# Depthwise convolution, prototype-gated expert mixing, two batch normalisations, residual and relu

A Trainium2 kernel in raw Bass, and a series of changes to it. Each change is traced through the code, then its result is given.

The kernel works in three phases, each a loop whose first two trips and last trip are written out by `staged`. In the first, the tensor engine convolves channel group 0 from `stack` in blocks of 32 channels, the tensor and vector engines share the taps of group 1, the scalar engine copies and measures the results, and the sync engine moves images in and results out to DRAM. In the second, chunks of 512 pixels are normalised, projected, gated by a softmax over prototype distances and mixed from four experts, with GPSIMD computing the low part of each chunk. In the third, the mixed units are scaled, added to x, passed through relu and stored through a ring of four slots. Counting semaphores, one per kind of step or per slot, order every engine and DMA, and the large buffers `xb` and `yb` serve several phases in turn.

## The inputs

The reference program's inputs, by name, type and shape:

~~~text
x: float32 [32, 256, 56, 56]
L0_conv_dw_w: float32 [256, 1, 3, 3]
L0_conv_bn1_scale: float32 [256]
L0_conv_bn1_bias: float32 [256]
L0_conv_proj_w: float32 [64, 256]
L0_conv_proj_b: float32 [64]
L0_conv_prototypes: float32 [4, 64]
L0_conv_gamma: float32 []
L0_conv_expert_w: float32 [4, 256, 256]
L0_conv_bn2_scale: float32 [256]
L0_conv_bn2_bias: float32 [256]
~~~

## The kernel

This version passes the check below.

~~~python
from contextlib import ExitStack
import concourse.bass as bass
from concourse import mybir
fp32 = mybir.dt.float32
f32r = mybir.dt.float32r
ALU = mybir.AluOpType
ACT = mybir.ActivationFunctionType
AX = mybir.AxisListType
N, C, H, W = 32, 256, 56, 56
E, D, COUT = 4, 64, 256
EPS = 1e-5
P = 128
G = C // P
HW = H * W
PIX = N * HW
IMAGES = 2
BLOCKS0 = P // 32
QUARTER = HW // 4
Q_ROWS = H // 4
SUB_ROWS = Q_ROWS // 2
ROWS = 8
PARTS = H // ROWS
TAPS = [(dy, dx) for dy in (-1, 0, 1) for dx in (-1, 0, 1)]
PE_TAPS = [[(0, 0)], [(0, 0), (-1, 0)]]
DVE_TAPS = [[t for t in TAPS if t not in on_pe] for on_pe in PE_TAPS]
MAX_PE_TAPS = max(map(len, PE_TAPS))
HALF = HW // 2
UNITS = N * G
RING = 4
TILES = 4
CH = TILES * P
CHUNKS = PIX // CH
SLOTS = 4
BANK = 512
BLOCKS = COUT // 32
def tap(dy, dx):
    return 3 * (dy + 1) + dx + 1
def span(d, n):
    return max(0, -d), min(n, n - d)
def wait(engine, sem, value):
    if isinstance(value, int) and value <= 0:
        return
    engine.wait_ge(sem, value)
def exists(unit):
    return not isinstance(unit, int) or unit >= 0
def build(nc, x, dw, bn1s, bn1b, projT, projb, proto, protoT, gamma, expT, bn2s, bn2b, out):
    conv = nc.dram_tensor("conv_scratch", (G, P, PIX), fp32, kind="Internal").ap()
    mixd = nc.dram_tensor("mixed_scratch", (G, P, PIX), fp32, kind="Internal").ap()
    x_units = x.rearrange("n (g p) h w -> (n g) p (h w)", g=G)
    out_units = out.rearrange("n (g p) h w -> (n g) p (h w)", g=G)
    conv_images = conv.rearrange("g p (n q) -> g n p q", n=N)
    conv_quarters = conv.rearrange("g (b c) (n a q) -> g n b a c q", c=32, n=N, a=4)
    mix_units = mixd.rearrange("g p (n q) -> n g p q", n=N)
    conv_chunks = conv.rearrange("g p (c q) -> c p g q", q=CH)
    mix_blocks = mixd.rearrange("g (h i) (c a q) -> c a i (g h) q", i=32, a=4, q=P)
    blocks_dram = [nc.dram_tensor(f"block_stats{n}", (P, blocks * 3), fp32, kind="Internal").ap()
                   for n, blocks in enumerate((BLOCKS0, BLOCKS))]
    ctx = ExitStack()
    with ctx:
        def sb(name, shape, dt=fp32):
            return ctx.enter_context(nc.sbuf_tensor(name, shape, dt))
        def sem(name):
            return ctx.enter_context(nc.semaphore(name))
        xb = sb("x_ring", [P, RING, HW])
        yb = sb("conv_ring", [P, RING, HW])
        stack = xb
        conv1, x1 = yb[:, 0:IMAGES], yb[:, IMAGES:2 * IMAGES]
        conv0 = sb("conv_blocks", [P, BLOCKS0, QUARTER])
        stack_w = sb("stack_weights", [P, BLOCKS0, 3, 32])
        stack_taps = sb("stack_taps", [P, BLOCKS0, 3])
        ring = xb[:, :, :].rearrange("p r q -> p (r q)")
        cv = ring[:, 0:SLOTS * G * CH].rearrange("p (s g q) -> p s g q", s=SLOTS, g=G)
        mo = ring[:, SLOTS * G * CH:2 * SLOTS * G * CH].rearrange("p (s b r q) -> p s b r q", s=2, b=BLOCKS, r=2)
        y32 = sb("y_full", [P, 2, G, CH])
        yh = sb("y_high", [P, SLOTS, G, CH], f32r)
        yl = sb("y_low", [P, SLOTS, G, CH], f32r)
        wload = yb[:, 0, 0:G * E * COUT].rearrange("p (k n) -> p k n", k=G)
        pload = yb[:, 1, 0:G * D].rearrange("p (k n) -> p k n", k=G)
        wh = sb("experts_high", [P, G, E * COUT], f32r)
        wl = sb("experts_low", [P, G, E * COUT], f32r)
        proj_for_high = sb("proj_high_low", [P, G, 2 * D], f32r)
        proj_for_low = sb("proj_none_high", [P, G, 2 * D], f32r)
        q_cross = sb("q_cross", [D, CH])
        qq = sb("q_and_square", [P, 2, CH])
        to_dist = sb("to_dist", [P, 32])
        logit_rows = sb("logit_rows", [P, 2, P])
        logit_t = sb("logit_pixels", [P, TILES, 32])
        top = sb("top_logit", [P, TILES])
        centered = sb("centered", [P, 2, TILES, E])
        ex = sb("exps", [P, 2, TILES, E])
        total = sb("exp_sum", [P, TILES])
        inv_total = sb("exp_sum_inverse", [P, TILES])
        gate = sb("gates", [P, 2, TILES, E])
        mix = sb("mix_ring", [P, TILES, COUT])
        ident = sb("identity", [P, P])
        diag = sb("tap_diagonals", [P, MAX_PE_TAPS, P])
        taps = sb("taps", [P, 9])
        halves = sb("half_sums", [P, IMAGES, 2, 2])
        image_sum = sb("image_sum", [P, IMAGES])
        minus_mean = sb("image_minus_mean", [P, IMAGES])
        block_sum = sb("block_sum", [P, IMAGES, BLOCKS0])
        block_minus_mean = sb("block_minus_mean", [P, IMAGES, BLOCKS0])
        block_squares = sb("block_squares", [P, IMAGES, BLOCKS0])
        st0 = sb("stats_group0", [P, N // IMAGES, IMAGES, BLOCKS0, 3])
        st1 = sb("stats_group1", [P, N // IMAGES, IMAGES, 3])
        st2 = sb("stats2_now", [P, 2, BLOCKS, 6])
        body_mv = sb("body_mean_var", [P, BLOCKS, 2])
        st2_all = sb("stats2", [P, CHUNKS // SLOTS, BLOCKS, 3])
        block_mv = sb("block_mean_var", [P, BLOCKS, 2])
        block_st = sb("block_stats_out", [P, BLOCKS, 3])
        channel_st = sb("channel_stats", [P, G, 4, 3])
        bnp = sb("bn_params", [P, 4, G])
        mv = sb("mean_var", [P, G, 2])
        var_eps, root_of = sb("var_eps", [P, G]), sb("root_of_var", [P, G])
        inverse, newton = sb("inverse_root", [P, G]), sb("newton", [P, G])
        aff = sb("bn_affine", [P, 2, 2, G])
        qb = sb("proj_bias", [P, 1])
        gam = sb("gamma_signs", [P, 3])
        pro = sb("prototypes", [P, D])
        prosq = sb("prototypes_sq", [P, D])
        pn2 = sb("prototype_norms", [P, 2])
        banks = [ctx.enter_context(nc.psum_tensor(f"bank{i}", [P, BANK], fp32)) for i in range(8)]
        expert_ps = [(banks[0], banks[1]), (banks[2], banks[3])]
        q_ps = banks[4]
        params = sem("params_loaded")
        ident_cleared, ident_ready = sem("ident_cleared"), sem("ident_ready")
        cleared, norms_ready, weights_ready = sem("cleared"), sem("norms_ready"), sem("weights_ready")
        stack_cleared = sem("stack_cleared")
        stack_in = [sem(f"stack_loaded{b}") for b in range(BLOCKS0)]
        x1_in = [sem(f"x1_loaded{m}") for m in range(IMAGES)]
        stack_done, stack_copied = sem("stack_done"), sem("stack_copied")
        block_summed, block_mean, block_squared = sem("block_summed"), sem("block_mean"), sem("block_squared")
        blocks_kept = sem("blocks_kept")
        conv0_out = [sem(f"conv0_stored{b}") for b in range(BLOCKS0)]
        conv1_out = [sem(f"conv1_stored{m}") for m in range(IMAGES)]
        setup, norm_step = sem("setup_steps"), sem("norm_steps")
        tap_added, mean_ready = sem("tap_added"), sem("image_mean_ready")
        image_summed, stats1_kept = sem("image_summed"), sem("stats1_kept")
        junk_written = sem("junk_written")
        body_aggregated, stats2_kept = sem("body_aggregated"), sem("stats2_kept")
        blocks_out, blocks_in, blocks_ready = sem("block_stats_stored"), sem("block_stats_loaded"), sem("block_stats_ready")
        cross_ready, q_ready = sem("q_cross_ready"), sem("q_ready")
        turned, top_ready = sem("logits_turned"), sem("top_ready")
        total_ready, inverse_ready, expert_added = sem("total_ready"), sem("inverse_ready"), sem("expert_added")
        part_done, part_copied = sem("conv_part_done"), sem("conv_part_copied")
        conv_ready = sem("conv_ready")
        var_ready, root_ready, norm_ready = sem("var_ready"), sem("root_ready"), sem("norm_ready")
        conv_in = [sem(f"conv_loaded{i}") for i in range(SLOTS)]
        y_high, y_low = sem("y_high"), sem("y_low")
        q_done, qq_ready = sem("q_done"), sem("qq_ready")
        dist_done, logits_ready = sem("dist_done"), sem("logits_ready")
        centered_ready, exp_ready, gates_ready = sem("centered_ready"), sem("exp_ready"), sem("gates_ready")
        experts_done, mix_begun, mixed = sem("experts_done"), sem("mix_begun"), sem("mixed")
        transposed, mix_measured = sem("transposed"), sem("mix_measured")
        mix_out = [sem(f"mix_stored{i}") for i in range(SLOTS)]
        x_again = [sem(f"x_reloaded{i}") for i in range(RING)]
        mix_in = [sem(f"mix_reloaded{i}") for i in range(RING)]
        summed, out_ready = sem("residual_added"), sem("out_ready")
        out_stored = [sem(f"out_stored{i}") for i in range(RING)]
        block = ctx.enter_context(nc.Block())
        ITS1, ITS2, ITS3 = N // IMAGES, CHUNKS // SLOTS, UNITS // RING
        N_PARAM_DMAS = 17
        def staged(engine, its, body):
            body(0, False)
            body(1, False)
            with engine.Fori(2, its - 1) as it:
                body(it, False)
            body(its - 1, True)
        def i_bank(b, half):
            return 2 * (b % 2) + half
        @block.sync
        def _(sp):
            with nc.allow_non_contiguous_dma(reason="small parameters, once"):
                sp.dma_start(taps[:, :], dw[P:C, :]).then_inc(params, 16)
                for d in range(3):
                    sp.dma_start(stack_taps[32 * d:32 * d + 32],
                                 dw[0:P, 3 * d:3 * d + 3].rearrange("(b c) t -> c b t", c=32)).then_inc(params, 16)
                sp.dma_start(gam[:, 0:1], gamma.partition_broadcast(P)).then_inc(params, 16)
                for i, v in enumerate((bn1s, bn1b, bn2s, bn2b)):
                    sp.dma_start(bnp[:, i, :], v.rearrange("(g p) -> p g", g=G)).then_inc(params, 16)
                sp.dma_start(qb[D:P, :], projb.rearrange("(p a) -> p a", a=1)).then_inc(params, 16)
                sp.dma_start(pload, projT.rearrange("(k p) d -> p k d", k=G)).then_inc(params, 16)
                sp.dma_start(wload, expT.rearrange("(k p) n -> p k n", k=G)).then_inc(params, 16)
                sp.wait_ge(cleared, 1)
                sp.dma_start(to_dist[0:D, 0:E], protoT).then_inc(params, 16)
                for j in range(4):
                    sp.dma_start(pro[32 * j:32 * j + E, :], proto).then_inc(params, 16)
            def load_block(n, b):
                for d in range(3):
                    h0, h1 = span(d - 1, H)
                    sp.dma_start(stack[32 * d:32 * d + 32, b, h0 * W:h1 * W],
                                 x_units[n * G, 32 * b:32 * b + 32, (h0 + d - 1) * W:(h1 + d - 1) * W]
                                 ).then_inc(stack_in[b], 16)
            def load_group1(n, m):
                sp.dma_start(x1[:, m, :], x_units[n * G + 1]).then_inc(x1_in[m], 16)
            def store_group1(n, m):
                sp.wait_ge(conv_ready, n + 1)
                sp.dma_start(conv_images[1, n], conv1[:, m, :]).then_inc(conv1_out[m], 16)
            for b in range(BLOCKS0):
                load_block(0, b)
            load_group1(0, 0)
            def body1(it, last):
                for m in range(IMAGES):
                    n = IMAGES * it + m
                    more = not (last and m + 1 >= IMAGES)
                    for b in range(BLOCKS0):
                        sp.wait_ge(stack_copied, 2 * (BLOCKS0 * n + b + 1))
                        for a in range(4):
                            sp.dma_start(conv_quarters[0, n, b, a], conv0[32 * a:32 * a + 32, b, :]
                                         ).then_inc(conv0_out[b], 16)
                        if more:
                            load_block(n + 1, b)
                    if exists(n - 1):
                        store_group1(n - 1, (m - 1) % IMAGES)
                    if more:
                        load_group1(n + 1, (m + 1) % IMAGES)
            staged(sp, ITS1, body1)
            store_group1(N - 1, IMAGES - 1)
            def blocks_to_dram(n, blocks):
                sp.wait_ge(blocks_ready, n + 1)
                sp.dma_start(blocks_dram[n], block_st[:, 0:blocks, :].rearrange("p b s -> p (b s)")
                             ).then_inc(blocks_out, 16)
            def blocks_from_dram(n, blocks):
                sp.wait_ge(blocks_out, 16 * (n + 1))
                with nc.allow_non_contiguous_dma(reason="small, once"):
                    for b in range(blocks):
                        sp.dma_start(channel_st[32 * (b % 4):32 * (b % 4) + 32, b // 4],
                                     blocks_dram[n][:, 3 * b:3 * b + 3].rearrange("(a i) s -> i a s", a=4)
                                     ).then_inc(blocks_in, 16)
            blocks_to_dram(0, BLOCKS0)
            for b in range(BLOCKS0):
                sp.wait_ge(conv0_out[b], 64 * N)
            for m in range(IMAGES):
                sp.wait_ge(conv1_out[m], 16 * ITS1)
            def load_chunk(c, slot):
                sp.dma_start(cv[:, slot], conv_chunks[c]).then_inc(conv_in[slot], 16)
            for c in range(SLOTS - 1):
                load_chunk(c, c)
            blocks_from_dram(0, BLOCKS0)
            def body2(it, last):
                for j in range(SLOTS):
                    c = SLOTS * it + j
                    if not (last and j + SLOTS - 1 >= SLOTS):
                        wait(sp, y_high, c)
                        load_chunk(c + SLOTS - 1, (j + SLOTS - 1) % SLOTS)
                    sp.wait_ge(transposed, TILES * (c + 1))
                    for a in range(4):
                        sp.dma_start(mix_blocks[c, a], mo[32 * a:32 * a + 32, j // 2, :, j % 2]).then_inc(mix_out[j], 16)
            staged(sp, ITS2, body2)
            for j in range(SLOTS):
                sp.wait_ge(mix_out[j], 64 * ITS2)
            sp.wait_ge(mix_measured, CHUNKS)
            blocks_to_dram(1, BLOCKS)
            blocks_from_dram(1, BLOCKS)
            def load_pair(n, g, slot):
                sp.dma_start(xb[:, slot, :], x_units[n * G + g]).then_inc(x_again[slot], 16)
                sp.dma_start(yb[:, slot, :], mix_units[n, g]).then_inc(mix_in[slot], 16)
            for k in range(RING - 1):
                load_pair(k // G, k % G, k)
            def body3(it, last):
                for k in range(RING):
                    u = RING * it + k
                    ahead = k + RING - 1
                    slot = ahead % RING
                    sp.wait_ge(out_ready, u + 1)
                    sp.dma_start(out_units[u], yb[:, k, :]).then_inc(out_stored[k], 16)
                    if not (last and ahead >= RING):
                        wait(sp, out_stored[slot], 16 * (it + ahead // RING))
                        load_pair(2 * it + ahead // G, ahead % G, slot)
            staged(sp, ITS3, body3)
            for k in range(RING):
                sp.wait_ge(out_stored[k], 16 * ITS3)
        @block.gpsimd
        def _(pool):
            nc.gpsimd.memset(ident[:, :], 0.0).then_inc(ident_cleared, 1)
            pool.wait_ge(ident_cleared, 1)
            nc.gpsimd.affine_select(out=ident[:, :], in_=ident[:, :], compare_op=ALU.not_equal, fill=1.0, base=0,
                                    pattern=[[-1, P]], channel_multiplier=1).then_inc(ident_ready, 1)
            def body2(it, last):
                for j in range(SLOTS):
                    c = SLOTS * it + j
                    pool.wait_ge(y_high, c + 1)
                    nc.gpsimd.tensor_tensor(yl[:, j], y32[:, j % 2], yh[:, j].bitcast(fp32),
                                            ALU.subtract).then_inc(y_low, 1)
            staged(pool, ITS2, body2)
        @block.scalar
        def _(act):
            act.wait_ge(params, 16 * N_PARAM_DMAS)
            nc.scalar.activation(prosq[:, :], pro[:, :], ACT.Square, accum_out=pn2[:, 0:1]).then_inc(norms_ready, 1)
            def copy_block(n, it, m, b):
                wait(act, conv0_out[b], 64 * n)
                wait(act, block_squared, BLOCKS0 * (n - 1) + b + 1)
                for s_ in range(2):
                    i = 2 * (BLOCKS0 * n + b) + s_
                    act.wait_ge(stack_done, i + 1)
                    size = SUB_ROWS * W
                    nc.scalar.activation(conv0[:, b, s_ * size:(s_ + 1) * size], banks[i_bank(b, s_)][:, 0:size],
                                         ACT.Copy).then_inc(stack_copied, 1)
            def measure_block(n, m, b):
                i = BLOCKS0 * n + b
                if b == 0:
                    wait(act, blocks_kept, n - 1)
                act.wait_ge(stack_copied, 2 * (i + 1))
                wait(act, block_squared, i)
                nc.scalar.activation(junk0, conv0[:, b, :], ACT.Identity,
                                     accum_out=block_sum[:, m, b:b + 1]).then_inc(block_summed, 1)
                act.wait_ge(block_summed, i + 1)
                nc.scalar.activation(block_minus_mean[:, m, b:b + 1], block_sum[:, m, b:b + 1], ACT.Copy,
                                     scale=-1.0 / QUARTER).then_inc(block_mean, 1)
                act.wait_ge(block_mean, i + 1)
                nc.scalar.activation(junk0, conv0[:, b, :], ACT.Square, bias=block_minus_mean[:, m, b:b + 1],
                                     accum_out=block_squares[:, m, b:b + 1]).then_inc(block_squared, 1)
            def measure_image(n, m):
                act.wait_ge(conv_ready, n + 1)
                wait(act, stats1_kept, n - IMAGES + 1)
                for h in range(2):
                    wait(act, junk_written, 4 * n + h)
                    nc.scalar.activation(junk1, conv1[:, m, h * HALF:(h + 1) * HALF], ACT.Identity,
                                         accum_out=halves[:, m, 0, h:h + 1]).then_inc(junk_written, 1)
                act.wait_ge(junk_written, 4 * n + 2)
                nc.scalar.activation(image_sum[:, m:m + 1], halves[:, m, 0, 0:1], ACT.Identity,
                                     bias=halves[:, m, 0, 1:2]).then_inc(image_summed, 1)
                act.wait_ge(image_summed, n + 1)
                nc.scalar.activation(minus_mean[:, m:m + 1], image_sum[:, m:m + 1], ACT.Copy,
                                     scale=-1.0 / HW).then_inc(mean_ready, 1)
                act.wait_ge(mean_ready, n + 1)
                for h in range(2):
                    wait(act, junk_written, 4 * n + 2 + h)
                    nc.scalar.activation(junk1, conv1[:, m, h * HALF:(h + 1) * HALF], ACT.Square,
                                         bias=minus_mean[:, m:m + 1],
                                         accum_out=halves[:, m, 1, h:h + 1]).then_inc(junk_written, 1)
            def body1(it, last):
                for m in range(IMAGES):
                    n = IMAGES * it + m
                    for b in range(BLOCKS0):
                        copy_block(n, it, m, b)
                        measure_block(n, m, b)
                        if b == 1 and exists(n - IMAGES):
                            measure_image(n - IMAGES, m)
                    wait(act, conv1_out[m], 16 * it)
                    wait(act, junk_written, 4 * (n - 1))
                    for r in range(PARTS):
                        act.wait_ge(part_done, PARTS * n + r + 1)
                        nc.scalar.activation(conv1[:, m, r * ROWS * W:(r + 1) * ROWS * W],
                                             banks[4 + r % 4][:, 0:ROWS * W], ACT.Copy).then_inc(part_copied, 1)
            junk0 = mix[:, :, :].rearrange("p t n -> p (t n)")[:, 0:QUARTER]
            junk1 = y32[:, :, :, :].rearrange("p a g q -> p (a g q)")[:, 0:HALF]
            act.wait_ge(weights_ready, 1)
            staged(act, ITS1, body1)
            for m in range(IMAGES):
                measure_image(N - IMAGES + m, m)
            def root(n):
                act.wait_ge(var_ready, n + 1)
                nc.scalar.activation(root_of[:, :], var_eps[:, :], ACT.Sqrt).then_inc(root_ready, 1)
            root(0)
            act.wait_ge(norm_ready, 1)
            def relu(c, it, j, piece):
                if piece == 0:
                    act.wait_ge(conv_in[j % SLOTS], 16 * (it + 1 + j // SLOTS))
                    wait(act, y_low, c - 1)
                    wait(act, experts_done, 2 * TILES * (c - SLOTS + 1))
                g = piece // 2
                y = (y32[:, j % 2], yh[:, j % SLOTS])[piece % 2]
                done = nc.scalar.activation(y[:, g].rearrange("p (t a i) -> p a t i", t=TILES, i=32),
                                            cv[:, j % SLOTS, g].rearrange("p (a t i) -> p a t i", t=TILES, i=32),
                                            ACT.Relu,
                                            scale=aff[:, 0, 0, g:g + 1], bias=aff[:, 0, 1, g:g + 1])
                if piece == 3:
                    done.then_inc(y_high, 1)
            def cross(c, j):
                act.wait_ge(q_done, c + 1)
                wait(act, q_ready, c)
                nc.scalar.activation(q_cross[:, :], q_ps[D:P, :], ACT.Identity, bias=qb[D:P, :]).then_inc(cross_ready, 1)
            def square(c, j):
                act.wait_ge(q_ready, c + 1)
                nc.scalar.activation(qq[D:P, j % 2], qq[0:D, j % 2], ACT.Square).then_inc(qq_ready, 1)
            def logits(c, j):
                act.wait_ge(dist_done, c + 1)
                wait(act, centered_ready, c - 1)
                nc.scalar.activation(logit_rows[:, j % 2], q_ps[:, 0:P], ACT.Identity,
                                     scale=gam[:, 2:3], bias=pn2[:, 1:2]).then_inc(logits_ready, 1)
            def exps(c, j):
                act.wait_ge(centered_ready, c + 1)
                wait(act, gates_ready, c - 1)
                nc.scalar.activation(ex[:, j % 2], centered[:, j % 2], ACT.Exp).then_inc(exp_ready, 1)
            def begin_mix(c, j, t):
                if t == 0:
                    act.wait_ge(gates_ready, c + 1)
                act.wait_ge(experts_done, 2 * (TILES * c + t) + 1)
                wait(act, transposed, TILES * (c - 1) + t + 1)
                nc.scalar.activation(mix[:, t], expert_ps[t % 2][0][:, 0:COUT], ACT.Copy,
                                     scale=gate[:, j % 2, t, 0:1]).then_inc(mix_begun, 1)
            for c in range(2):
                for piece in range(4):
                    relu(c, 0, c, piece)
            cross(0, 0)
            square(0, 0)
            logits(0, 0)
            exps(0, 0)
            def body2(it, last):
                for j in range(SLOTS):
                    c = SLOTS * it + j
                    more, two_more = not (last and j + 1 >= SLOTS), not (last and j + 2 >= SLOTS)
                    begin_mix(c, j, 0)
                    if more:
                        cross(c + 1, j + 1)
                    if two_more:
                        relu(c + 2, it, j + 2, 0)
                        relu(c + 2, it, j + 2, 1)
                    if more:
                        square(c + 1, j + 1)
                    begin_mix(c, j, 1)
                    if two_more:
                        relu(c + 2, it, j + 2, 2)
                    if more:
                        logits(c + 1, j + 1)
                    begin_mix(c, j, 2)
                    if two_more:
                        relu(c + 2, it, j + 2, 3)
                    if more:
                        exps(c + 1, j + 1)
                    begin_mix(c, j, 3)
            staged(act, ITS2, body2)
            root(1)
            def body3(it, last):
                for k in range(RING):
                    act.wait_ge(summed, RING * it + k + 1)
                    nc.scalar.activation(yb[:, k, :], yb[:, k, :], ACT.Relu,
                                         bias=aff[:, 1, 1, k % G:k % G + 1]).then_inc(out_ready, 1)
            staged(act, ITS3, body3)
        @block.tensor
        def _(pe):
            pe.wait_ge(weights_ready, 1)
            pe.wait_ge(stack_cleared, 1)
            def stacked(n, b, s_):
                i = 2 * (BLOCKS0 * n + b) + s_
                wait(pe, stack_copied, i - 3)
                sums = banks[i_bank(b, s_)][:, 0:SUB_ROWS * W].rearrange("p (h w) -> p h w", w=W)
                image = stack[:, b, :].rearrange("p (h w) -> p h w", w=W)
                for d, dx in enumerate((0, -1, 1)):
                    w0, w1 = span(dx, W)
                    for a in range(4):
                        h0 = a * Q_ROWS + s_ * SUB_ROWS
                        done = nc.tensor.matmul(sums[32 * a:32 * a + 32, :, w0:w1], stack_w[:, b, dx + 1, :],
                                                image[:, h0:h0 + SUB_ROWS, w0 + dx:w1 + dx],
                                                start=d == 0, stop=d == 2)
                done.then_inc(stack_done, 1)
            def diagonal(n, m, r):
                wait(pe, part_copied, PARTS * n + r - 3 if r >= 4 else PARTS * (n - 1) + (r + 5 if r < 3 else 4))
                image = x1[:, m, :].rearrange("p (h w) -> p h w", w=W)
                sums = banks[4 + r % 4][:, 0:ROWS * W].rearrange("p (h w) -> p h w", w=W)
                for i, (dy, dx) in enumerate(PE_TAPS[m]):
                    (h0, h1), (w0, w1) = span(dy, H), span(dx, W)
                    h0, h1 = max(h0, r * ROWS), min(h1, (r + 1) * ROWS)
                    done = nc.tensor.matmul(sums[:, h0 - r * ROWS:h1 - r * ROWS, w0:w1], diag[:, i, :],
                                            image[:, h0 + dy:h1 + dy, w0 + dx:w1 + dx],
                                            start=i == 0, stop=i == len(PE_TAPS[m]) - 1)
                done.then_inc(part_done, 1)
            def body1(it, last):
                for m in range(IMAGES):
                    n = IMAGES * it + m
                    for b in range(BLOCKS0):
                        pe.wait_ge(stack_in[b], 48 * (n + 1))
                        for s_ in range(2):
                            stacked(n, b, s_)
                    pe.wait_ge(x1_in[m], 16 * (it + 1))
                    for r in range(PARTS):
                        diagonal(n, m, r)
            staged(pe, ITS1, body1)
            def project(c, j):
                pe.wait_ge(y_low, c + 1)
                wait(pe, logits_ready, c)
                passes = [(w, y, k) for k in range(G) for w, y in ((proj_for_high, yh), (proj_for_low, yl))]
                for i, (w, y, k) in enumerate(passes):
                    done = nc.tensor.matmul(q_ps[:, :], w[:, k, :], y[:, j % SLOTS, k, :],
                                            start=i == 0, stop=i == len(passes) - 1)
                done.then_inc(q_done, 1)
            def distances(c, j):
                pe.wait_ge(qq_ready, c + 1)
                pixels = qq[:, j % 2, :].rearrange("p (t a i) -> p a t i", t=TILES, i=32)
                for a in range(4):
                    done = nc.tensor.matmul(q_ps[32 * a:32 * a + 32, 0:P], to_dist[:, :], pixels[:, a],
                                            start=True, stop=True)
                done.then_inc(dist_done, 1)
            def experts(c, j, t):
                for half in range(2):
                    if half == 0:
                        wait(pe, expert_added, (E - 2) * (TILES * c + t - 2) + 1)
                    else:
                        wait(pe, mixed, TILES * c + t - 1)
                    passes = [(y, w, k) for k in range(G) for y, w in ((yh, wh), (yh, wl), (yl, wh))]
                    for i, (y, w, k) in enumerate(passes):
                        done = nc.tensor.matmul(expert_ps[t % 2][half][:, :], y[:, j, k, t * P:(t + 1) * P],
                                                w[:, k, half * BANK:(half + 1) * BANK],
                                                start=i == 0, stop=i == len(passes) - 1)
                    done.then_inc(experts_done, 1)
            pe.wait_ge(norm_ready, 1)
            project(0, 0)
            distances(0, 0)
            def body2(it, last):
                for j in range(SLOTS):
                    c = SLOTS * it + j
                    more = not (last and j + 1 >= SLOTS)
                    experts(c, j, 0)
                    if more:
                        project(c + 1, j + 1)
                    experts(c, j, 1)
                    if more:
                        distances(c + 1, j + 1)
                    experts(c, j, 2)
                    experts(c, j, 3)
            staged(pe, ITS2, body2)
        @block.vector
        def _(dve):
            steps = [0]
            def then(instruction):
                instruction.then_inc(setup, 1)
                steps[0] += 1
                dve.wait_ge(setup, steps[0])
            nc.vector.memset(pro[:, :], 0.0)
            then(nc.vector.memset(to_dist[:, :], 0.0))
            nc.vector.memset(to_dist[D:P, 0:E], 1.0).then_inc(cleared, 1)
            nc.vector.memset(stack[0:32, :, 0:W], 0.0)
            nc.vector.memset(stack[64:96, :, HW - W:HW], 0.0)
            nc.vector.memset(stack[96:128, :, :], 0.0).then_inc(stack_cleared, 1)
            dve.wait_ge(params, 16 * N_PARAM_DMAS)
            dve.wait_ge(ident_ready, 1)
            for whole, high, low in ((wload, wh[:, :, :], wl[:, :, :]),
                                     (pload[:, :, 0:D], proj_for_high[:, :, 0:D], proj_for_high[:, :, D:2 * D])):
                then(nc.vector.tensor_copy(high, whole))
                nc.vector.tensor_tensor(low, whole, high.bitcast(fp32), ALU.subtract)
            nc.vector.memset(proj_for_low[:, :, 0:D].bitcast(fp32), 0.0)
            nc.vector.tensor_copy(proj_for_low[:, :, D:2 * D], pload[:, :, 0:D])
            nc.vector.memset(st0[:, :, :, :, 0], float(QUARTER))
            nc.vector.memset(st1[:, :, :, 0], float(HW))
            then(nc.vector.memset(stack_w[:, :, :, :], 0.0))
            nc.vector.tensor_scalar(to_dist[0:D, 0:E], to_dist[0:D, 0:E], -2.0, None, ALU.mult)
            then(nc.vector.tensor_scalar(gam[:, 1:2], gam[:, 0:1], -1.0, None, ALU.mult))
            then(nc.vector.tensor_tensor(gam[:, 2:3], gam[:, 0:1], gam[:, 1:2], ALU.min))
            dve.wait_ge(norms_ready, 1)
            nc.vector.tensor_tensor(pn2[:, 1:2], pn2[:, 0:1], gam[:, 2:3], ALU.mult)
            for d in range(3):
                own = slice(32 * d, 32 * d + 32)
                for b in range(BLOCKS0):
                    for dx in range(3):
                        nc.vector.tensor_scalar(stack_w[own, b, dx, :], ident[own, own],
                                                stack_taps[own, b, dx:dx + 1], None, ALU.mult)
            for i, (dy, dx) in enumerate(max(PE_TAPS, key=len)):
                done = nc.vector.tensor_scalar(diag[:, i, :], ident[:, :], taps[:, tap(dy, dx):tap(dy, dx) + 1],
                                               None, ALU.mult)
            done.then_inc(weights_ready, 1)
            def body1(it, last):
                between = [len(taps_) - 1 for taps_ in DVE_TAPS]
                for m in range(IMAGES):
                    n = IMAGES * it + m
                    dve.wait_ge(part_copied, PARTS * (n + 1))
                    image = x1[:, m, :].rearrange("p (h w) -> p h w", w=W)
                    sums = conv1[:, m, :].rearrange("p (h w) -> p h w", w=W)
                    for i, (dy, dx) in enumerate(DVE_TAPS[m]):
                        if i:
                            dve.wait_ge(tap_added, sum(between) * it + sum(between[:m]) + i)
                        (h0, h1), (w0, w1) = span(dy, H), span(dx, W)
                        onto = sums[:, h0:h1, w0:w1]
                        done = nc.vector.scalar_tensor_tensor(
                            out=onto, in0=image[:, h0 + dy:h1 + dy, w0 + dx:w1 + dx],
                            scalar=taps[:, tap(dy, dx):tap(dy, dx) + 1], in1=onto, op0=ALU.mult, op1=ALU.add)
                        done.then_inc(tap_added if i < between[m] else conv_ready, 1)
                    keep_blocks(n, it, m)
                    if exists(n - IMAGES):
                        keep_image(n - IMAGES, it - 1, m)
            def keep_blocks(n, it, m):
                dve.wait_ge(block_squared, BLOCKS0 * (n + 1))
                nc.vector.tensor_scalar(st0[:, it, m, :, 1], block_minus_mean[:, m, :], -1.0, None, ALU.mult)
                nc.vector.tensor_copy(st0[:, it, m, :, 2], block_squares[:, m, :]).then_inc(blocks_kept, 1)
            def keep_image(n, it, m):
                dve.wait_ge(junk_written, 4 * (n + 1))
                nc.vector.tensor_scalar(st1[:, it, m, 1:2], minus_mean[:, m:m + 1], -1.0, None, ALU.mult)
                nc.vector.tensor_tensor(st1[:, it, m, 2:3], halves[:, m, 1, 0:1], halves[:, m, 1, 1:2],
                                        ALU.add).then_inc(stats1_kept, 1)
            staged(dve, ITS1, body1)
            norm_steps = [0]
            def step(instruction):
                instruction.then_inc(norm_step, 1)
                norm_steps[0] += 1
                dve.wait_ge(norm_step, norm_steps[0])
            def normalise(n):
                nc.vector.tensor_scalar(var_eps[:, :], mv[:, :, 1], EPS, None, ALU.add).then_inc(var_ready, 1)
                dve.wait_ge(root_ready, n + 1)
                step(nc.vector.reciprocal(inverse[:, :], root_of[:, :]))
                step(nc.vector.tensor_tensor(newton[:, :], inverse[:, :], inverse[:, :], ALU.mult))
                step(nc.vector.tensor_tensor(newton[:, :], newton[:, :], var_eps[:, :], ALU.mult))
                step(nc.vector.tensor_scalar(newton[:, :], newton[:, :], -0.5, 1.5, ALU.mult, ALU.add))
                step(nc.vector.tensor_tensor(inverse[:, :], inverse[:, :], newton[:, :], ALU.mult))
                step(nc.vector.tensor_tensor(aff[:, n, 0], inverse[:, :], bnp[:, 2 * n], ALU.mult))
                step(nc.vector.tensor_tensor(newton[:, :], mv[:, :, 0], aff[:, n, 0], ALU.mult))
                nc.vector.tensor_tensor(aff[:, n, 1], bnp[:, 2 * n + 1], newton[:, :],
                                        ALU.subtract).then_inc(norm_ready, 1)
            def combine_blocks(stats, blocks, count):
                for b in range(blocks):
                    done = nc.vector.bn_aggr(block_mv[:, b, :], stats(b))
                step(done)
                nc.vector.memset(block_st[:, 0:blocks, 0], float(count))
                nc.vector.tensor_copy(block_st[:, 0:blocks, 1], block_mv[:, 0:blocks, 0])
                nc.vector.tensor_scalar(block_st[:, 0:blocks, 2], block_mv[:, 0:blocks, 1], float(count), None,
                                        ALU.mult).then_inc(blocks_ready, 1)
            dve.wait_ge(blocks_kept, N)
            combine_blocks(lambda b: st0[:, :, :, b, :].rearrange("p i m s -> p (i m) s"), BLOCKS0, N * QUARTER)
            for m in range(IMAGES):
                keep_image(N - IMAGES + m, ITS1 - 1, m)
            dve.wait_ge(stats1_kept, N)
            step(nc.vector.bn_aggr(mv[:, 1, :], st1[:, :, :, :].rearrange("p i m s -> p (i m) s")))
            dve.wait_ge(blocks_in, 16 * BLOCKS0)
            step(nc.vector.bn_aggr(mv[:, 0, :], channel_st[:, 0]))
            normalise(0)
            def sum_q(c, j):
                dve.wait_ge(cross_ready, c + 1)
                wait(dve, dist_done, c - 1)
                nc.vector.tensor_tensor(qq[0:D, j % 2], q_ps[0:D, :], q_cross[:, :], ALU.add).then_inc(q_ready, 1)
            def turn(c, j):
                dve.wait_ge(logits_ready, c + 1)
                wait(dve, centered_ready, c)
                nc.vector.transpose(logit_t[:, :, :].rearrange("p t e -> p (t e)"),
                                    logit_rows[:, j % 2]).then_inc(turned, 1)
            def find_top(c, j):
                dve.wait_ge(turned, c + 1)
                nc.vector.tensor_reduce(out=top[:, :], in_=logit_t[:, :, 0:E], axis=AX.X,
                                        op=ALU.max).then_inc(top_ready, 1)
            def center(c, j):
                dve.wait_ge(top_ready, c + 1)
                nc.vector.tensor_tensor(centered[:, j % 2], logit_t[:, :, 0:E],
                                        top[:, :].unsqueeze(2).broadcast_to([P, TILES, E]),
                                        ALU.subtract).then_inc(centered_ready, 1)
            def sum_exps(c, j):
                dve.wait_ge(exp_ready, c + 1)
                wait(dve, gates_ready, c)
                nc.vector.tensor_reduce(out=total[:, :], in_=ex[:, j % 2], axis=AX.X,
                                        op=ALU.add).then_inc(total_ready, 1)
            def invert(c, j):
                dve.wait_ge(total_ready, c + 1)
                nc.vector.reciprocal(inv_total[:, :], total[:, :]).then_inc(inverse_ready, 1)
            def gates(c, j):
                dve.wait_ge(inverse_ready, c + 1)
                wait(dve, mixed, TILES * (c - 1))
                nc.vector.tensor_tensor(gate[:, j % 2], ex[:, j % 2],
                                        inv_total[:, :].unsqueeze(2).broadcast_to([P, TILES, E]),
                                        ALU.mult).then_inc(gates_ready, 1)
            def add_expert(c, j, t, e):
                if e == 1:
                    dve.wait_ge(mix_begun, TILES * c + t + 1)
                else:
                    dve.wait_ge(expert_added, (E - 2) * (TILES * c + t) + e - 1)
                if e == 2:
                    dve.wait_ge(experts_done, 2 * (TILES * c + t + 1))
                nc.vector.scalar_tensor_tensor(
                    out=mix[:, t], in0=expert_ps[t % 2][e // 2][:, (e % 2) * COUT:(e % 2 + 1) * COUT],
                    scalar=gate[:, j % 2, t, e:e + 1], in1=mix[:, t],
                    op0=ALU.mult, op1=ALU.add).then_inc(expert_added if e < E - 1 else mixed, 1)
            def transpose(c, it, j, t):
                dve.wait_ge(mixed, TILES * c + t + 1)
                if t == 0:
                    wait(dve, mix_out[j], 64 * it)
                    if j % 2 == 0:
                        wait(dve, mix_measured, c - 2)
                nc.vector.transpose(mo[:, j // 2, :, j % 2, t * 32:(t + 1) * 32],
                                    mix[:, t].rearrange("p (b q) -> p b q", q=32)).then_inc(transposed, 1)
            def measure(c, it, j, t):
                if j == 2 and t == 0:
                    wait(dve, stats2_kept, it)
                if t == 0:
                    dve.wait_ge(transposed, TILES * (c - j % 2))
                pair, b = 1 - j // 2, 4 * (j % 2) + t
                done = nc.vector.bn_stats(st2[:, pair, b, :], mo[:, pair, b].rearrange("p r q -> p (r q)"))
                if t == TILES - 1:
                    done.then_inc(mix_measured, 1)
            def aggregate(it):
                dve.wait_ge(mix_measured, SLOTS * (it + 1))
                nc.vector.tensor_scalar(st2_all[:, it, :, 0], st2[:, 0, :, 0], float(SLOTS), None, ALU.mult)
                for b in range(BLOCKS):
                    done = nc.vector.bn_aggr(body_mv[:, b, :], st2[:, :, b, :])
                done.then_inc(body_aggregated, 1)
                dve.wait_ge(body_aggregated, it + 1)
                nc.vector.tensor_copy(st2_all[:, it, :, 1], body_mv[:, :, 0])
                nc.vector.tensor_scalar(st2_all[:, it, :, 2], body_mv[:, :, 1], float(SLOTS * P), None,
                                        ALU.mult).then_inc(stats2_kept, 1)
            sum_q(0, 0)
            for step_of_softmax in (turn, find_top, center, sum_exps, invert, gates):
                step_of_softmax(0, 0)
            def body2(it, last):
                for j in range(SLOTS):
                    c = SLOTS * it + j
                    more = not (last and j + 1 >= SLOTS)
                    soon = [[], [], [turn, find_top, center], [sum_exps, invert, gates]]
                    for t in range(TILES):
                        steps = soon[t] if more else []
                        for e in range(1, E):
                            add_expert(c, j, t, e)
                            if steps:
                                steps[e - 1](c + 1, j + 1)
                            if e == 1 and t:
                                transpose(c, it, j, t - 1)
                            elif e == 1 and exists(c - 1):
                                transpose(c - 1, it if j else it - 1, (j - 1) % SLOTS, TILES - 1)
                            if e == 2 and exists(c - 2):
                                measure(c, it, j, t)
                        if t == 0 and more:
                            sum_q(c + 1, j + 1)
                    if j == 1 and exists(it - 1):
                        aggregate(it - 1)
            staged(dve, ITS2, body2)
            transpose(CHUNKS - 1, ITS2 - 1, SLOTS - 1, TILES - 1)
            for j in range(2):
                for t in range(TILES):
                    measure(CHUNKS + j, ITS2, j, t)
            aggregate(ITS2 - 1)
            dve.wait_ge(stats2_kept, ITS2)
            combine_blocks(lambda b: st2_all[:, :, b, :], BLOCKS, CHUNKS * 32 * TILES)
            dve.wait_ge(blocks_in, 16 * (BLOCKS0 + BLOCKS))
            for g in range(G):
                step(nc.vector.bn_aggr(mv[:, g, :], channel_st[:, g]))
            normalise(1)
            def body3(it, last):
                for k in range(RING):
                    dve.wait_ge(x_again[k], 16 * (it + 1))
                    dve.wait_ge(mix_in[k], 16 * (it + 1))
                    nc.vector.scalar_tensor_tensor(out=yb[:, k, :], in0=yb[:, k, :],
                                                   scalar=aff[:, 1, 0, k % G:k % G + 1], in1=xb[:, k, :],
                                                   op0=ALU.mult, op1=ALU.add).then_inc(summed, 1)
            staged(dve, ITS3, body3)
def kernel(**inputs):
    import numpy as np
    import concourse.bacc as bacc
    from concourse.bass_utils import run_bass_kernel_spmd
    arr = {k.replace("L0_conv_", ""): np.asarray(v) for k, v in inputs.items()}
    laid = {
        "x": arr["x"],
        "dw": arr["dw_w"].reshape(C, 9),
        "bn1s": arr["bn1_scale"], "bn1b": arr["bn1_bias"],
        "projT": arr["proj_w"].T, "projb": arr["proj_b"],
        "proto": arr["prototypes"], "protoT": arr["prototypes"].T,
        "gamma": arr["gamma"].reshape(1),
        "expT": arr["expert_w"].transpose(2, 0, 1).reshape(C, E * COUT),
        "bn2s": arr["bn2_scale"], "bn2b": arr["bn2_bias"],
    }
    laid = {k: np.ascontiguousarray(v) for k, v in laid.items()}
    nc = bacc.Bacc("TRN2", target_bir_lowering=False, num_devices=1)
    args = [nc.dram_tensor(f"in_{k}", v.shape, mybir.dt.from_np(v.dtype), kind="ExternalInput").ap() for k, v in laid.items()]
    out = nc.dram_tensor("out", (N, COUT, H, W), fp32, kind="ExternalOutput").ap()
    build(nc, *args, out)
    result = run_bass_kernel_spmd(nc, [{f"in_{k}": v for k, v in laid.items()}], core_ids=[0])
    return result.results[0]["out"]
~~~

## The check

Each version is built for the chip and then run in the instruction-level simulator with its race detector on. The run must end, and the outputs must be finite and agree with the reference within bounds. A version can fail by a data race (a PSUM bank conflict among them), a semaphore race, a deadlock, NaN or inf, wrong values, a read of memory that it has not written, or a refusal by the build. The simulator fills memory that was never written with NaN and refuses most reads of bytes that still belong to an earlier tile.

## Change 1, to the kernel above

~~~diff
--- before.py
+++ after.py
@@ -237,6 +237,11 @@
             for c in range(SLOTS - 1):
                 load_chunk(c, c)
             blocks_from_dram(0, BLOCKS0)
+            def load_x(n, g, slot):
+                sp.dma_start(yb[:, slot, :], x_units[n * G + g]).then_inc(x_again[slot], 16)
+            sp.wait_ge(junk_written, 4 * N)
+            for k in range(RING):
+                load_x(k // G, k % G, k)
             def body2(it, last):
                 for j in range(SLOTS):
                     c = SLOTS * it + j
@@ -252,21 +257,26 @@
             sp.wait_ge(mix_measured, CHUNKS)
             blocks_to_dram(1, BLOCKS)
             blocks_from_dram(1, BLOCKS)
+            def load_mix(n, g, slot):
+                sp.dma_start(xb[:, slot, :], mix_units[n, g]).then_inc(mix_in[slot], 16)
             def load_pair(n, g, slot):
-                sp.dma_start(xb[:, slot, :], x_units[n * G + g]).then_inc(x_again[slot], 16)
-                sp.dma_start(yb[:, slot, :], mix_units[n, g]).then_inc(mix_in[slot], 16)
+                load_x(n, g, slot)
+                load_mix(n, g, slot)
             for k in range(RING - 1):
-                load_pair(k // G, k % G, k)
+                load_mix(k // G, k % G, k)
             def body3(it, last):
                 for k in range(RING):
                     u = RING * it + k
                     ahead = k + RING - 1
                     slot = ahead % RING
                     sp.wait_ge(out_ready, u + 1)
-                    sp.dma_start(out_units[u], yb[:, k, :]).then_inc(out_stored[k], 16)
+                    sp.dma_start(out_units[u], xb[:, k, :]).then_inc(out_stored[k], 16)
                     if not (last and ahead >= RING):
                         wait(sp, out_stored[slot], 16 * (it + ahead // RING))
-                        load_pair(2 * it + ahead // G, ahead % G, slot)
+                        if isinstance(u, int) and u == 0:
+                            load_mix(ahead // G, ahead % G, slot)
+                        else:
+                            load_pair(2 * it + ahead // G, ahead % G, slot)
             staged(sp, ITS3, body3)
             for k in range(RING):
                 sp.wait_ge(out_stored[k], 16 * ITS3)
@@ -334,7 +344,8 @@
                     n = IMAGES * it + m
                     for b in range(BLOCKS0):
                         copy_block(n, it, m, b)
-                        measure_block(n, m, b)
+                        if b < BLOCKS0 - 1:
+                            measure_block(n, m, b)
                         if b == 1 and exists(n - IMAGES):
                             measure_image(n - IMAGES, m)
                     wait(act, conv1_out[m], 16 * it)
@@ -343,6 +354,7 @@
                         act.wait_ge(part_done, PARTS * n + r + 1)
                         nc.scalar.activation(conv1[:, m, r * ROWS * W:(r + 1) * ROWS * W],
                                              banks[4 + r % 4][:, 0:ROWS * W], ACT.Copy).then_inc(part_copied, 1)
+                    measure_block(n, m, BLOCKS0 - 1)
             junk0 = mix[:, :, :].rearrange("p t n -> p (t n)")[:, 0:QUARTER]
             junk1 = y32[:, :, :, :].rearrange("p a g q -> p (a g q)")[:, 0:HALF]
             act.wait_ge(weights_ready, 1)
@@ -412,9 +424,9 @@
                     begin_mix(c, j, 1)
                     if two_more:
                         relu(c + 2, it, j + 2, 2)
+                    begin_mix(c, j, 2)
                     if more:
                         logits(c + 1, j + 1)
-                    begin_mix(c, j, 2)
                     if two_more:
                         relu(c + 2, it, j + 2, 3)
                     if more:
@@ -482,8 +494,8 @@
                     done = nc.tensor.matmul(q_ps[32 * a:32 * a + 32, 0:P], to_dist[:, :], pixels[:, a],
                                             start=True, stop=True)
                 done.then_inc(dist_done, 1)
-            def experts(c, j, t):
-                for half in range(2):
+            def experts(c, j, t, halves=(0, 1)):
+                for half in halves:
                     if half == 0:
                         wait(pe, expert_added, (E - 2) * (TILES * c + t - 2) + 1)
                     else:
@@ -505,9 +517,10 @@
                     if more:
                         project(c + 1, j + 1)
                     experts(c, j, 1)
+                    experts(c, j, 2, (0,))
                     if more:
                         distances(c + 1, j + 1)
-                    experts(c, j, 2)
+                    experts(c, j, 2, (1,))
                     experts(c, j, 3)
             staged(pe, ITS2, body2)
         @block.vector
@@ -722,8 +735,8 @@
                 for k in range(RING):
                     dve.wait_ge(x_again[k], 16 * (it + 1))
                     dve.wait_ge(mix_in[k], 16 * (it + 1))
-                    nc.vector.scalar_tensor_tensor(out=yb[:, k, :], in0=yb[:, k, :],
-                                                   scalar=aff[:, 1, 0, k % G:k % G + 1], in1=xb[:, k, :],
+                    nc.vector.scalar_tensor_tensor(out=xb[:, k, :], in0=xb[:, k, :],
+                                                   scalar=aff[:, 1, 0, k % G:k % G + 1], in1=yb[:, k, :],
                                                    op0=ALU.mult, op1=ALU.add).then_inc(summed, 1)
             staged(dve, ITS3, body3)
 def kernel(**inputs):
~~~

The change preloads x into `yb` before the mixing phase, loads the mixed units into `xb`, adds and stores there, and reorders `measure_block`, `logits` and `distances`. Two things are to be checked: whether the first loads into `yb` start only after every earlier reader of those slots, and whether the final `ACT.Relu` works on the buffer that the vector engine writes and `out_units` is stored from.

`measure_image` raises `junk_written` four times per image, so `4 * N`, 128, is the full count over 32 images. Its passes are the scalar engine's last reads of `conv1`, slots 0 and 1 of `yb`, and the `conv1_out` waits cover the stores from there. Each image's passes start after `act.wait_ge(conv_ready, n + 1)`. The last tap addition sets `conv_ready`, and it runs after `part_copied` shows the matmuls finished, so `x1` in slots 2 and 3 has no reader left. The first loads are ordered.

In the last phase the vector engine writes `out=xb[:, k, :]`, and `out_units[u]` is stored from `xb[:, k, :]`. The scalar engine's line is not in the diff: its `ACT.Relu` still reads and writes `yb[:, k, :]`, which now holds x.

The waits on `x_again`, `mix_in`, `summed`, `out_ready` and `out_stored` still order every access, so nothing races. But the relu and the bias `aff[:, 1, 1, k % G:k % G + 1]` go to a buffer that is never stored. Each output unit is the scaled mix plus x, with no bias and with its negatives kept.

Verdict: it gives wrong values.

Result: the version gave wrong values.

~~~text
output 0 (32, 256, 56, 56): relative error 1.170e+00 (under 2e-2 is asked for); farthest at (8, 164, 35, 45): -10.269123077392578 for 0.0
~~~

## Change 2, to the kernel above

~~~diff
--- before.py
+++ after.py
@@ -237,6 +237,11 @@
             for c in range(SLOTS - 1):
                 load_chunk(c, c)
             blocks_from_dram(0, BLOCKS0)
+            def load_x(n, g, slot):
+                sp.dma_start(yb[:, slot, :], x_units[n * G + g]).then_inc(x_again[slot], 16)
+            sp.wait_ge(junk_written, 4 * N)
+            for k in range(RING):
+                load_x(k // G, k % G, k)
             def body2(it, last):
                 for j in range(SLOTS):
                     c = SLOTS * it + j
~~~

The change adds a wait on `junk_written` and four loads of x into the `yb` slots before the mixing phase, each incrementing `x_again`, and leaves the last phase as it was. Two things are to be checked: whether `junk_written` at `4 * N` means that `yb` has no reader left, and whether each `x_again` wait in `body3` means that the x load into `xb` has landed.

`measure_image` raises `junk_written` four times per image, so 128 comes with the last pass over image 31. Those passes read `conv1`, slots 0 and 1, and begin after `conv_ready`. The last tap addition sets `conv_ready` after the matmuls and taps have read `x1`, slots 2 and 3. The `conv1_out` waits cover the stores. At 128 no reader of `yb` is left.

The preload brings `x_again[k]` to 16, so in trip `it` the wait for `16 * (it + 1)` is met without that trip's x load into `xb`. The next line waits for `mix_in[k]` at `16 * (it + 1)`, a count the preload does not touch. `load_pair` issues x, then the mix, on one queue, both over 128 partitions and so on all 16 DMA engines.

The Trainium skill's page "DMA: Bandwidth & Descriptors" states that an engine's semaphore increment lands only after that engine's earlier writes. The full `mix_in` count thus means that x has landed too. By the same rule the `mix_out` waits put the preload before the mix loads that overwrite it in `yb`.

Verdict: it passes the check.

Result: the version passed the check.

## Change 3, on top of change 2

~~~diff
--- before.py
+++ after.py
@@ -257,21 +257,26 @@
             sp.wait_ge(mix_measured, CHUNKS)
             blocks_to_dram(1, BLOCKS)
             blocks_from_dram(1, BLOCKS)
+            def load_mix(n, g, slot):
+                sp.dma_start(xb[:, slot, :], mix_units[n, g]).then_inc(mix_in[slot], 16)
             def load_pair(n, g, slot):
-                sp.dma_start(xb[:, slot, :], x_units[n * G + g]).then_inc(x_again[slot], 16)
-                sp.dma_start(yb[:, slot, :], mix_units[n, g]).then_inc(mix_in[slot], 16)
+                load_x(n, g, slot)
+                load_mix(n, g, slot)
             for k in range(RING - 1):
-                load_pair(k // G, k % G, k)
+                load_mix(k // G, k % G, k)
             def body3(it, last):
                 for k in range(RING):
                     u = RING * it + k
                     ahead = k + RING - 1
                     slot = ahead % RING
                     sp.wait_ge(out_ready, u + 1)
-                    sp.dma_start(out_units[u], yb[:, k, :]).then_inc(out_stored[k], 16)
+                    sp.dma_start(out_units[u], xb[:, k, :]).then_inc(out_stored[k], 16)
                     if not (last and ahead >= RING):
                         wait(sp, out_stored[slot], 16 * (it + ahead // RING))
-                        load_pair(2 * it + ahead // G, ahead % G, slot)
+                        if isinstance(u, int) and u == 0:
+                            load_mix(ahead // G, ahead % G, slot)
+                        else:
+                            load_pair(2 * it + ahead // G, ahead % G, slot)
             staged(sp, ITS3, body3)
             for k in range(RING):
                 sp.wait_ge(out_stored[k], 16 * ITS3)
@@ -339,7 +344,8 @@
                     n = IMAGES * it + m
                     for b in range(BLOCKS0):
                         copy_block(n, it, m, b)
-                        measure_block(n, m, b)
+                        if b < BLOCKS0 - 1:
+                            measure_block(n, m, b)
                         if b == 1 and exists(n - IMAGES):
                             measure_image(n - IMAGES, m)
                     wait(act, conv1_out[m], 16 * it)
@@ -348,6 +354,7 @@
                         act.wait_ge(part_done, PARTS * n + r + 1)
                         nc.scalar.activation(conv1[:, m, r * ROWS * W:(r + 1) * ROWS * W],
                                              banks[4 + r % 4][:, 0:ROWS * W], ACT.Copy).then_inc(part_copied, 1)
+                    measure_block(n, m, BLOCKS0 - 1)
             junk0 = mix[:, :, :].rearrange("p t n -> p (t n)")[:, 0:QUARTER]
             junk1 = y32[:, :, :, :].rearrange("p a g q -> p (a g q)")[:, 0:HALF]
             act.wait_ge(weights_ready, 1)
@@ -417,9 +424,9 @@
                     begin_mix(c, j, 1)
                     if two_more:
                         relu(c + 2, it, j + 2, 2)
+                    begin_mix(c, j, 2)
                     if more:
                         logits(c + 1, j + 1)
-                    begin_mix(c, j, 2)
                     if two_more:
                         relu(c + 2, it, j + 2, 3)
                     if more:
@@ -430,7 +437,7 @@
             def body3(it, last):
                 for k in range(RING):
                     act.wait_ge(summed, RING * it + k + 1)
-                    nc.scalar.activation(yb[:, k, :], yb[:, k, :], ACT.Relu,
+                    nc.scalar.activation(xb[:, k, :], xb[:, k, :], ACT.Relu,
                                          bias=aff[:, 1, 1, k % G:k % G + 1]).then_inc(out_ready, 1)
             staged(act, ITS3, body3)
         @block.tensor
@@ -487,8 +494,8 @@
                     done = nc.tensor.matmul(q_ps[32 * a:32 * a + 32, 0:P], to_dist[:, :], pixels[:, a],
                                             start=True, stop=True)
                 done.then_inc(dist_done, 1)
-            def experts(c, j, t):
-                for half in range(2):
+            def experts(c, j, t, halves=(0, 1)):
+                for half in halves:
                     if half == 0:
                         wait(pe, expert_added, (E - 2) * (TILES * c + t - 2) + 1)
                     else:
@@ -510,9 +517,10 @@
                     if more:
                         project(c + 1, j + 1)
                     experts(c, j, 1)
+                    experts(c, j, 2, (0,))
                     if more:
                         distances(c + 1, j + 1)
-                    experts(c, j, 2)
+                    experts(c, j, 2, (1,))
                     experts(c, j, 3)
             staged(pe, ITS2, body2)
         @block.vector
@@ -727,8 +735,8 @@
                 for k in range(RING):
                     dve.wait_ge(x_again[k], 16 * (it + 1))
                     dve.wait_ge(mix_in[k], 16 * (it + 1))
-                    nc.vector.scalar_tensor_tensor(out=yb[:, k, :], in0=yb[:, k, :],
-                                                   scalar=aff[:, 1, 0, k % G:k % G + 1], in1=xb[:, k, :],
+                    nc.vector.scalar_tensor_tensor(out=xb[:, k, :], in0=xb[:, k, :],
+                                                   scalar=aff[:, 1, 0, k % G:k % G + 1], in1=yb[:, k, :],
                                                    op0=ALU.mult, op1=ALU.add).then_inc(summed, 1)
             staged(dve, ITS3, body3)
 def kernel(**inputs):
~~~

The change moves the mixed units, residual sum, relu and store to `xb`, uses the x preloaded in `yb`, defers the last `measure_block` of each image, and reorders `logits` and `distances`. Two things are to be checked: whether every unit gets exactly one x load and one mix load, matching `x_again` and `mix_in`, and whether the new orders leave every semaphore wait satisfiable.

The preload puts x of units 0 to 3 into `yb`. Before the loop `load_mix` takes units 0 to 2, and at `u == 0` it takes unit 3 alone. Steps 1 to 60 call `load_pair` for unit `u + 3`, from 4 to 63, and the last three steps load nothing. That makes 64 loads of each kind, and unit `RING * it + k` is number `it + 1` on both semaphores, as `16 * (it + 1)` asks. A slot is refilled after `out_ready` ends its sum and relu and `out_stored` its store.

The deferred `measure_block` keeps the order of `i`, so `block_squared` passes the same values. The copies before it need only `part_done` and work of image n - 2.

`begin_mix(c, j, 2)` needs `experts_done` at 8c + 5, which the first half of tile 2 gives ahead of `distances`; that half needs only tile 0's first addition. `logits` needs `distances`, whose `qq_ready` comes from `square`, earlier on the scalar engine. The second half needs `mixed` at 4c + 1, again tile 0. In `body2` the vector engine calls `turn` only after tile 2's first addition, so no wait closes a circle.

Verdict: it passes the check.

Result: the version passed the check.

## Change 4, on top of change 3

~~~diff
--- before.py
+++ after.py
@@ -239,7 +239,6 @@
             blocks_from_dram(0, BLOCKS0)
             def load_x(n, g, slot):
                 sp.dma_start(yb[:, slot, :], x_units[n * G + g]).then_inc(x_again[slot], 16)
-            sp.wait_ge(junk_written, 4 * N)
             for k in range(RING):
                 load_x(k // G, k % G, k)
             def body2(it, last):
~~~

The change removes the sync engine's wait on `junk_written` ahead of the four x loads into `yb`. Two things are to be checked: whether the remaining waits order the loads into slots 0 and 1 after the last `measure_image` reads of `conv1`, and whether they order the loads into slots 2 and 3 after the last reads of `x1`.

After its loop the scalar engine calls `measure_image` for images 30 and 31, four passes each over `conv1[:, 0]` and `conv1[:, 1]`, which are slots 0 and 1 of `yb`. Ahead of the x loads the sync engine waits for `blocks_ready`, `conv0_out`, `conv1_out` and `blocks_out`. `blocks_ready` follows `blocks_kept` at 32, which follows `block_squared` at 128, given by the last `measure_block` before those two calls. `conv1_out` counts the stores from `conv1`, and `blocks_out` the block statistics; neither counts a measuring pass.

Nothing the sync engine waits for therefore depends on a pass of `measure_image(30, 0)`. `load_x(0, 0, 0)` can write `yb[:, 0, :]` while the `ACT.Square` passes of image 30 still read `conv1[:, 0]`. Slot 1 stands open in the same way for image 31.

For slots 2 and 3, `store_group1(N - 1, IMAGES - 1)` waits for `conv_ready` at 32. That is set by the last tap addition of image 31, after `part_copied` shows the matmuls done, so the reads of `x1` are over. The load into slot 0 races with the scalar engine's reads.

Verdict: it fails with a data race.

Result: the version failed with a data race.

~~~text
RaceCondition: Single-core race (core 0)
WRITE(conv_ring) without proper synchronization with prior op READ(conv_ring) which is Activation instruction #1050, but this WRITE is only synchronized with Activation instructions through #1045. The current op is SDMA packets on HWDGE queue of SP (qSPDynamicHW) engines 0,1,2,3,4,5,6,7,8,9,10,11,12,13,14,15 (#985 on engine 0).
Prior Instruction I-1874 : ACT Activation wait:S[junk_written]>=122 out=[dt.float32@y_full_set:[[2048, 128], [1, 1568]], dt.float32@half_sums_set+2:[[8, 128], [1, 1]]] in=[dt.float32@conv_ring_set:[[12544, 128], [1, 1568]], dt.float32@image_minus_mean_set:[[2, 128], [1, 1]], 1, 0] func=ActivationFunctionType.Square  update:S[junk_written]++1
[cut]
~~~

## Change 5, to the kernel above

~~~diff
--- before.py
+++ after.py
@@ -288,7 +288,7 @@
             act.wait_ge(params, 16 * N_PARAM_DMAS)
             nc.scalar.activation(prosq[:, :], pro[:, :], ACT.Square, accum_out=pn2[:, 0:1]).then_inc(norms_ready, 1)
             def copy_block(n, it, m, b):
-                wait(act, conv0_out[b], 64 * n)
+                wait(act, conv0_out[b], 16 * n)
                 wait(act, block_squared, BLOCKS0 * (n - 1) + b + 1)
                 for s_ in range(2):
                     i = 2 * (BLOCKS0 * n + b) + s_
@@ -334,7 +334,8 @@
                     n = IMAGES * it + m
                     for b in range(BLOCKS0):
                         copy_block(n, it, m, b)
-                        measure_block(n, m, b)
+                        if b < BLOCKS0 - 1:
+                            measure_block(n, m, b)
                         if b == 1 and exists(n - IMAGES):
                             measure_image(n - IMAGES, m)
                     wait(act, conv1_out[m], 16 * it)
~~~

The change lowers the `conv0_out` wait in `copy_block` from `64 * n` to `16 * n`, and skips `measure_block` for block `BLOCKS0 - 1` in the block loop. Two things are to be checked: whether that wait holds until all four quarter stores of the previous image have read `conv0`, and whether `block_squared` still reaches every value that `copy_block`, `measure_block` and `keep_blocks` wait for.

For each image and block the sync engine issues four quarter stores from `conv0`, and each adds 16 to `conv0_out[b]`. After image 0 the count for block 0 is 64. `copy_block` of image 1 now waits for 16, which the first store alone reaches and which still holds after the fourth. Passing the wait does not fix which stores are done. On a chip the copies would still follow the stores: they wait for `stack_done`, whose matmuls wait for `load_block` transfers queued behind the stores on the same 16 DMA engines, and an engine's increment lands after its earlier writes. The wait itself is still ambiguous, since the first store's increment and the fourth's both meet it, and that is a semaphore race.

Block 3 is never measured, so image 0 brings `block_squared` only to 3. `copy_block` of image 1, block 0, asks for 1 and passes. `measure_block` then asks for 4 and stops the scalar engine, the only one that raises the count; `keep_blocks` also waits for 4.

That second fault is a deadlock, but it stands behind the `conv0_out` wait in the scalar engine's order, so the semaphore race on `conv0_out[0]` is met first.

Verdict: it fails with a semaphore race.

Result: the version failed with a semaphore race.

~~~text
SemaphoreRace: Activation (I-1145) waits for semaphore $119 conv0_stored0 >= 16, which can be met by SP (I-84) (incremented it to 16) and also by SP (I-87) (incremented it to 64): on hardware the wait may pass after either.
~~~

## Change 6, to the kernel above

~~~diff
--- before.py
+++ after.py
@@ -229,7 +229,7 @@
                                      ).then_inc(blocks_in, 16)
             blocks_to_dram(0, BLOCKS0)
             for b in range(BLOCKS0):
-                sp.wait_ge(conv0_out[b], 64 * N)
+                sp.wait_ge(conv0_out[b], 16 * N)
             for m in range(IMAGES):
                 sp.wait_ge(conv1_out[m], 16 * ITS1)
             def load_chunk(c, slot):
~~~

The change lowers the sync engine's wait on each `conv0_out` semaphore, ahead of the first `load_chunk`, from `64 * N` to `16 * N`. Two things are to be checked: whether every store into `conv_quarters` has landed before `load_chunk` reads `conv_chunks`, and whether the matmuls have finished reading `stack` before `load_chunk` writes the same bytes through `cv`.

Four stores per block and image take `conv0_out[b]` to 2048, and the wait now asks for 512. `copy_block` of image 31 waited for 1984, and the sync engine waited for its `stack_copied`, so the lowered wait is met on arrival and says nothing of image 31. The next waits ask `conv1_out[m]` for 256, the full count of 16 stores each. The last of these, `store_group1(N - 1, IMAGES - 1)`, is issued after every conv0 store on the same queue and spans 128 partitions, hence all 16 DMA engines. The Trainium skill's page "DMA: Bandwidth & Descriptors" states that an engine's increment lands only after all its earlier writes. The full count thus shows every quarter in DRAM before `load_chunk` reads.

The matmuls on `stack` raise `stack_done`, the scalar engine's copies wait for it and raise `stack_copied`, and the sync engine waits for `2 * (BLOCKS0 * n + b + 1)` before each block's stores. For image 31, block 3, that is 256, the full count. Every matmul has read `stack` before `load_chunk` writes there through `cv`.

Verdict: it passes the check.

Result: the version passed the check.

## Change 7, on top of change 3

~~~diff
--- before.py
+++ after.py
@@ -344,8 +344,7 @@
                     n = IMAGES * it + m
                     for b in range(BLOCKS0):
                         copy_block(n, it, m, b)
-                        if b < BLOCKS0 - 1:
-                            measure_block(n, m, b)
+                        measure_block(n, m, b)
                         if b == 1 and exists(n - IMAGES):
                             measure_image(n - IMAGES, m)
                     wait(act, conv1_out[m], 16 * it)
~~~

The change makes the block loop call `measure_block` for every block again, and keeps the call for block `BLOCKS0 - 1` after the `conv1` copies. Two things are to be checked: whether `keep_blocks` reads `block_minus_mean` and `block_squares` only after their last write for that image, and whether waits on `block_summed` and `block_mean` hold each activation until its operand is written.

In image 0 the loop now calls `measure_block` for blocks 0 to 3, and `block_squared` reaches 4. `keep_blocks` waits for `BLOCKS0 * (n + 1)`, which is 4. The call after the `conv1` copies runs block 3 again and rewrites column 3 of `block_minus_mean` and `block_squares`, with only a fifth increment to show for it. The reads in `keep_blocks` are not ordered against these writes, which is a fault.

The repeated call has `i` equal to 3. Its `ACT.Identity` pass writes `block_sum[:, 0, 3:4]` and will raise `block_summed` from 4 to 5. The `ACT.Copy` after it waits for `i + 1`, 4, already reached in the loop, so it can read `block_sum` before the accumulated value is written. The wait on `block_mean` at 4 is equally spent. Image 0 would reread an equal sum, but image 1's block 0 waits for 5, already supplied, and can read an unfilled column.

The `ACT.Copy` issues right behind the pass, while the vector engine still has eight tap additions after `part_copied` reaches 7. The race on `block_sum` is met first.

Verdict: it fails with a data race.

Result: the version failed with a data race.

~~~text
RaceCondition: Single-core race (core 0)
READ(block_sum) without proper synchronization with prior op WRITE(block_sum) which is Activation instruction #29, but this READ is only synchronized with Activation instructions through #24.
Prior Instruction I-1153 : ACT Activation wait:S[block_squared]>=3 out=[dt.float32@mix_ring_set:[[1024, 128], [1, 784]], dt.float32@block_sum_set+3:[[8, 128], [1, 1]]] in=[dt.float32@conv_blocks_set+2352:[[3136, 128], [1, 784]], 0, 1, 0] func=ActivationFunctionType.Identity  update:S[block_summed]++1
Current Instruction I-1155 : ACT Activation wait:S[block_summed]>=4 out=[dt.float32@block_minus_mean_set+3:[[8, 128], [1, 1]]] in=[dt.float32@block_sum_set+3:[[8, 128], [1, 1]], 0, -0.0012755102040816326, 0] func=ActivationFunctionType.Copy  update:S[block_mean]++1
~~~
